# A change to a kernel

A Trainium2 kernel in raw Bass for eight cores. Each change is traced through the code before it is run; then its result is given, and at the end why.

## The inputs

The reference program's inputs, by name, type and shape, before any split over the cores:

~~~text
x: float32 [4, 128, 64, 160]
L0_conv_w1: float32 [128, 128]
L0_conv_b1: float32 [128]
L0_conv_g1: float32 [128]
L0_conv_be1: float32 [128]
L0_conv_m1: float32 [128]
L0_conv_v1: float32 [128]
L0_conv_off_w: float32 [27, 256, 3, 3]
L0_conv_off_b: float32 [27]
L0_conv_dcn_w: float32 [128, 128, 3, 3]
L0_conv_dcn_b: float32 [128]
L0_conv_g2: float32 [128]
L0_conv_be2: float32 [128]
L0_conv_m2: float32 [128]
L0_conv_v2: float32 [128]
L1_conv_kernel_td: float32 [128, 1, 9, 128]
L1_conv_kernel_dt: float32 [128, 1, 9, 128]
L1_conv_kernel_lr: float32 [128, 1, 9, 128]
L1_conv_kernel_rl: float32 [128, 1, 9, 128]
~~~

## The kernel

This version passes the check below. Parts that the changes do not touch are left out, as marked.

~~~python
from contextlib import ExitStack
import numpy as np
import concourse.bass as bass
from concourse import mybir
F32 = mybir.dt.float32
I32 = mybir.dt.int32
U32 = mybir.dt.uint32
ALU = mybir.AluOpType
ACT = mybir.ActivationFunctionType
B, C, H, W = 4, 128, 64, 160
P = 128
CORES = 8
CORE_OF_IMAGE = (0, 2, 4, 6)
WP = W + 2
PADDED = (H + 2) * WP + 2
TAPS = 9
CORNERS = 4
PATCH = CORNERS * C
TABLE_W = W + 2
TABLE_ROWS = (H + 2) * TABLE_W
TR, TC = 4, 32
BLOCKS, JT = H // TR, W // TC
TILES = BLOCKS * JT
OFFS = 3 * TAPS
KX = 3
STRIDE = 32
SLOTS = 3
GROUP_TAPS = 3
PAIRED_TAPS = 6
BLEND_SLOTS = 3
QUAD = 4
QUADS = TILES // QUAD
INSIDE_SLOTS = 3
FLIPS = 3
FLIP_ROWS = TR + 2
FEAT_ROWS = 16
SP = 4
SW = W + 2 * SP
COL = H + 2 * SP
V_STEPS, H_STEPS = H - 1, W - 1
CUT_FIRST, CUT_STEPS = 100, 11
EPS = 1e-5
STATS = H // 2
N_CONST = 2 * P + JT * 2 * TAPS + OFFS
assert TR * TC == P and C == P and JT * TAPS <= P
def shape_constants():
    c = np.zeros((P, N_CONST), np.float32)
    c[:, 0:P] = np.eye(P, dtype=np.float32)
    c[:, P:2 * P] = np.kron(np.eye(C // 4), np.full((4, 4), 0.25))
    p, tap = np.arange(P), np.arange(TAPS)
    at = np.zeros((P, JT, 2, TAPS), np.float32)
    at[:, :, 0, :] = (p // TC)[:, None, None] + (tap // 3 - 1)
    at[:, :, 1, :] = (p % TC)[:, None, None] + (np.arange(JT) * TC)[None, :, None] + (tap % 3 - 1)
    c[:, 2 * P:N_CONST - OFFS] = at.reshape(P, -1)
    for kx in range(KX):
        c[kx * STRIDE:kx * STRIDE + OFFS, N_CONST - OFFS:] = np.eye(OFFS, dtype=np.float32)
    return c
def feat_units(b):
    return range(0, 3) if b == 0 else range(2 * b + 1, min(2 * b + 3, H // 2))
def first_fill(b):
    return sum(len(feat_units(k)) + 2 for k in range(b))
def build(nc, x, xflip, table, consts, params, w1t, offw, offb, dcnw, sweepw, out):
    with ExitStack() as ctx:
        def sb(name, shape, dt=F32):
            return ctx.enter_context(nc.sbuf_tensor(name, shape, dt))
        def sem(name):
            return ctx.enter_context(nc.semaphore(name))
        cst = sb("cst", [P, N_CONST])
        ident, avg4 = cst[:, 0:P], cst[:, P:2 * P]
# ... lines 70 to 79 left out
        inv1, inv2, c1, c2 = (bn[:, k:k + 1] for k in (2, 3, 4, 5))
# ... lines 81 to 87 left out
        img = sb("img", [P, H, W])
        flip = sb("flip", [P, FLIPS, FLIP_ROWS * WP])
        featx = sb("featx", [P, (FEAT_ROWS + 2) * WP])
# ... lines 91 to 103 left out
        wts = sb("wts", [P, 2, JT, TAPS, CORNERS])
        inside = sb("inside", [P, P])
# ... lines 106 to 110 left out
        corners = big[:, 0:blend_at].rearrange("p (s k c n) -> p s k c n", s=SLOTS, k=TAPS, c=CORNERS)
        blend = big[:, blend_at:samp_at].rearrange("p (s k n) -> p s k n", s=BLEND_SLOTS, k=TAPS)
        samp = big[:, samp_at:samp_at + 2 * samp_size].rearrange("p (q k i n) -> p q k i n", q=2, k=TAPS, i=QUAD)
        dcn_mean = big[:, samp_at:samp_at + JT * P].rearrange("p (j n) -> p j n", j=JT)
        out_cols = big[:, 0:W * H].rearrange("p (w h) -> p w h", h=H)
        sweep_w = big[:, 2 * slot_size:3 * slot_size].rearrange("p (s k o) -> p s k o", s=4, o=C)
        state = big[:, blend_at:blend_at + H * SW].rearrange("p (h w) -> p h w", w=SW)
        assert W * H <= 2 * slot_size + 2 * TAPS * C and TILES % SLOTS == 2 and (TILES - 3) % SLOTS == 2
        pre = sb("pre", [P, QUAD, TR, TC])
        col = sb("col", [P, 2, COL])
        def bank(name):
            return ctx.enter_context(nc.psum_tensor(name, [P, 512], F32))
        turned = [bank(f"turned{u}") for u in range(3)]
        pacc = [bank(f"pacc{u}") for u in range(2)]
        pconv = [bank(f"pconv{u}") for u in range(2)]
        poff = bank("poff")
        psmall, pinside = pacc[1], poff[:, 2 * P:3 * P]
        const_in = sem("const_in")
        w1_in = sem("w1_in")
        offw_in = sem("offw_in")
# ... lines 131 to 147 left out
        mean_kept = sem("mean_kept")
# ... lines 149 to 151 left out
        conv_mm = sem("conv_mm")
        conv_kept = sem("conv_kept")
        off_mm = sem("off_mm")
        calc = sem("calc")
        off_ready = sem("off_ready")
        mask_ready = sem("mask_ready")
        idx_ready = sem("idx_ready")
        wts_ready = sem("wts_ready")
        inside_ready = sem("inside_ready")
        inside_mm = sem("inside_mm")
        inside_kept = sem("inside_kept")
        fetched = [[sem(f"fetched{s}_{u}") for u in range(3)] for s in range(SLOTS)]
        scaled = sem("scaled")
        mixed = sem("mixed")
        blended = sem("blended")
        turn_mm = sem("turn_mm")
        samp_ready = sem("samp_ready")
        acc_mm = sem("acc_mm")
        acc_done = sem("acc_done")
        pre_ready = sem("pre_ready")
        inv2_ready = sem("inv2_ready")
        mid_ready = sem("mid_ready")
        pads_zero = sem("pads_zero")
# ... lines 175 to 181 left out
        out_saved = sem("out_saved")
        def quad_runs(q):
            runs = []
            for i in range(QUAD):
                b, j = tile_at(QUAD * q + i)
                if runs and runs[-1][2] == b:
                    runs[-1][1] = i + 1
                else:
                    runs.append([i, i + 1, b, j])
            return runs
        def tile_at(t):
            return divmod(t, JT)
        def pixels(image, t):
            b, j = tile_at(t)
            return image[:, b * TR:(b + 1) * TR, j * TC:(j + 1) * TC]
        def padded_rows(a, r0, r1):
            return a[:, r0 * WP:r1 * WP].rearrange("p (r w) -> p r w", w=WP)[:, :, 1:1 + W]
        def feat_bank(b, n):
            return turned[n] if b == 0 else pconv[n % 2]
        cuts = [*range(W, 16, -16), 16, 4, 0]
        stores = [(lo, hi) for hi, lo in zip(cuts, cuts[1:])]
        def row_of(sweep, t):
            return t + 1 if sweep == 0 else H - 2 - t
        def row_part(n, part):
            cut = CUT_FIRST - SP * (n % CUT_STEPS)
            return (0, cut) if part == 0 else (cut, W)
        def parts_needed(n, part):
            return 2 * n if part or n % CUT_STEPS == 0 else 2 * n - 1
        def col_of(sweep, t):
            return t + 1 if sweep == 2 else W - 2 - t
# ... lines 212 to 215 left out
        def _(sp):
            for b in range(BLOCKS):
                sp.dma_start(img[:, b * TR:(b + 1) * TR, :], x[:, b * TR:(b + 1) * TR, :]).then_inc(x_in[b], 16)
                if b == 0:
                    sp.dma_start(cst[:], consts).then_inc(const_in, 16)
                    sp.dma_start(prm[:], params).then_inc(const_in, 16)
                    sp.dma_start(offb_sb[:], offb.partition_broadcast(P)).then_inc(const_in, 16)
            sp.dma_start(w1_sb[:], w1t).then_inc(w1_in, 16)
            for b in range(BLOCKS):
                if b >= FLIPS:
                    sp.wait_ge(conv_mm, first_fill(b - FLIPS + 1))
                sp.dma_start(flip[:, b % FLIPS, :], xflip[:, b * TR * WP:(b * TR + FLIP_ROWS) * WP]).then_inc(flip_in[b], 16)
                if b == 0:
                    sp.dma_start(offw_sb[:], offw).then_inc(offw_in, 16)
                if b == 1:
                    sp.dma_start(dcn_sb[:], dcnw).then_inc(dcn_in, 16)
            sp.wait_ge(blended, TILES - SLOTS + 1)
            sp.wait_ge(fetched[(TILES - 1) % SLOTS][2], 16 * GROUP_TAPS * ((TILES - 1) // SLOTS + 1))
            for s in range(4):
                sp.dma_start(sweep_w[:, s], sweepw[:, s]).then_inc(sweep_w_in[s], 16)
            for n, (lo, hi) in enumerate(stores):
                sp.wait_ge(out_ready, W - lo)
                sp.dma_start(out[:, lo:hi, :], out_cols[:, lo:hi, :]).then_inc(out_saved, 16)
            sp.wait_ge(out_saved, 16 * len(stores))
        @block.gpsimd
        def _(pool):
            pool.memset(featx[:], 0.0).then_inc(zeroed, 1)
            for t in range(TILES):
                b, j = tile_at(t)
                s = t % SLOTS
                if j == 0:
                    pool.wait_ge(idx_ready, b + 1)
                if t >= SLOTS:
                    pool.wait_ge(blended, t - SLOTS + 1)
                for k in range(TAPS):
                    pool.indirect_dma_start(
                        out=corners[:, s, k].rearrange("p c n -> p (c n)"), out_offset=None, in_=table,
                        in_offset=bass.IndirectOffsetOnAxis(ap=idx[:, b % 2, j, k:k + 1], axis=0)).then_inc(fetched[s][k // GROUP_TAPS], 16)
            pool.wait_ge(acc_mm, QUADS)
            pool.memset(state[:, :, 0:SP], 0.0).then_inc(pads_zero, 1)
            pool.memset(state[:, :, SP + W:SW], 0.0).then_inc(pads_zero, 1)
            pool.wait_ge(mid_ready, QUADS)
            for n in range(W):
                w = W - 1 - n
                pool.wait_ge(col_ready, H_STEPS + 1 + n)
                pool.tensor_tensor(out_cols[:, w, :], img[:, :, w], col[:, (H_STEPS + n) % 2, SP:SP + H], ALU.add).then_inc(out_ready, 1)
        @block.tensor
        def _(pe):
            def group_average(n):
                for k in range(2):
                    pe.wait_ge(gn_step, 5 * n + 1 + 2 * k)
                    src = mv[:, 0:1] if k == 0 else dev[:, 1:2]
                    pe.matmul(psmall[:, k:k + 1], avg4, src, start=True, stop=True).then_inc(avg_mm, 1)
            def feats(b):
                n = first_fill(b)
                for i, unit in enumerate(feat_units(b)):
                    if b:
                        pe.wait_ge(conv_kept, n + i - 1)
                    pe.matmul(feat_bank(b, n + i)[:, 0:2 * W], w1r[:], img[:, 2 * unit:2 * unit + 2, :].rearrange("p r w -> p (r w)"),
                              start=True, stop=True).then_inc(conv_mm, 1)
            def offset_half(b, i, sources=(0, 1)):
                n = first_fill(b) + len(feat_units(b)) + i
                if 0 in sources:
                    pe.wait_ge(flip_ready, b + 1)
                if 1 in sources:
                    pe.wait_ge(conv_kept, n - i)
                for k in range(6):
                    if k // 3 in sources:
                        at = (2 * i + k % 3) * WP
                        if k < 3:
                            rows = flip[:, b % FLIPS, at:at + 2 * WP]
                        else:
                            at += b * TR % FEAT_ROWS * WP
                            rows = featx[:, at:at + 2 * WP]
                        mm = pe.matmul(pconv[n % 2][0:KX * STRIDE, 0:2 * WP], offw_sb[:, k, :], rows,
                                       start=(k == 0), stop=(k == 5))
                if 1 in sources:
                    mm.then_inc(conv_mm, 1)
            def keep_clock_up(n):
                for _ in range(n):
                    pe.matmul(poff[:, 0:2 * P], ident, cst[:, 0:2 * P], start=True, stop=True)
            def offsets(b):
                pe.wait_ge(conv_kept, first_fill(b + 1))
                if b:
                    pe.wait_ge(inside_kept, b)
                for j in range(JT):
                    mm = pe.matmul(poff[:, j * OFFS:(j + 1) * OFFS], ysb[0:KX * STRIDE, j].rearrange("p r c -> p (r c)"),
                                   sum_kx, start=True, stop=True)
                mm.then_inc(off_mm, 1)
            def turn_inside(b):
                pe.wait_ge(inside_ready, b + 1)
                pe.transpose(pinside, inside[:], ident).then_inc(inside_mm, 1)
            def turn(t):
                pe.wait_ge(blended, t + 1)
                if t:
                    pe.wait_ge(samp_ready, t)
                else:
                    pe.wait_ge(mean_ready, 2)
                for k in range(TAPS):
                    u, i = divmod(k, GROUP_TAPS)
                    mm = pe.transpose(turned[u][:, i * P:(i + 1) * P], blend[:, t % BLEND_SLOTS, k, :], ident)
                mm.then_inc(turn_mm, 1)
            def product(q):
                acc = pacc[q % 2]
                if q >= 2:
                    pe.wait_ge(pre_ready, q - 1)
                for i in range(QUAD):
                    b, j = tile_at(QUAD * q + i)
                    if i == 0 or j == 0:
                        pe.wait_ge(inside_kept, b + 1)
                    pe.matmul(acc[:, i * P:(i + 1) * P], mean_w[:, j, :], inside_t[:, b % INSIDE_SLOTS, :], start=(i == 0), stop=False)
                for i0, i1, b, j in quad_runs(q):
                    row = b * TR % FEAT_ROWS + 1
                    rows = padded_rows(featx, row, row + TR)[:, :, j * TC:(j + i1 - i0) * TC]
                    pe.matmul(acc[:, i0 * P:i1 * P], ident, rows.rearrange("p r (j c) -> p j r c", c=TC), start=False, stop=False)
                pe.wait_ge(samp_ready, QUAD * (q + 1))
                for k in range(TAPS):
                    mm = pe.matmul(acc[:], dcn_sb[:, k, :], samp[:, q % 2, k].rearrange("p i n -> p (i n)"),
                                   start=False, stop=(k == TAPS - 1))
                mm.then_inc(acc_mm, 1)
            pe.wait_ge(const_in, 48)
            pe.wait_ge(x_in[BLOCKS - 8], 16)
            keep_clock_up(10)
            group_average(0)
            pe.wait_ge(norm_ready, 1)
            pe.wait_ge(w1_in, 16)
            pe.matmul(psmall[:, 2:3], w1_sb[:], norm[:, 0, 1:2], start=True, stop=True).then_inc(c1_mm, 1)
            pe.wait_ge(w1_scaled, 1)
            feats(0)
# ... lines 345 to 352 left out
            for k in range(TAPS):
                mm = pe.matmul(psmall[:, 4 + k:5 + k], dcn_sb[:, k, :], norm[:, 0, 1:2], start=True, stop=True)
            mm.then_inc(mean_mm, 1)
            pe.wait_ge(mean_kept, 1 + JT)
            for j in range(JT):
                mm = pe.transpose(turned[j // 4][:, (j % 4) * P:(j % 4 + 1) * P], dcn_mean[:, j, :], ident)
            mm.then_inc(mean_turned, 1)
            turn_inside(0)
            feats(1)
            offset_half(1, 0)
            offset_half(1, 1)
            pe.wait_ge(dcn_scaled, 1)
            for t in range(TILES + 1):
                b, j = tile_at(t)
                if t < TILES:
                    turn(t)
                if b + 1 < BLOCKS:
                    if b and j == 0:
                        offset_half(b + 1, 1)
                    if j == 0:
                        offsets(b + 1)
                    if j == 2:
                        turn_inside(b + 1)
                if b + 2 < BLOCKS:
                    if j == JT - 2:
                        feats(b + 2)
                    if j == JT - 1:
                        offset_half(b + 2, 0)
                if t >= QUAD and t % QUAD == 0:
                    product(t // QUAD - 1)
            keep_clock_up(4)
            group_average(1)
            keep_clock_up(2)
            pe.wait_ge(pads_zero, 2)
            pe.wait_ge(state_norm, 1)
            for sweep in range(2):
                pe.wait_ge(sweep_w_in[sweep], 16)
                for t in range(V_STEPS):
                    n = sweep * V_STEPS + t
                    prev = row_of(sweep, t - 1)
                    for part in range(2):
# ... lines 394 to 396 left out
                        for k in range(TAPS):
                            for half in (slice(0, C // 2), slice(C // 2, C)):
                                mm = pe.matmul(turned[part][half, 0:hi - lo], sweep_w[:, sweep, k, half],
                                               state[:, prev, lo + k:hi + k], start=(k == 0), stop=(k == TAPS - 1))
                        mm.then_inc(row_mm, 1)
            for sweep in range(2, 4):
                pe.wait_ge(sweep_w_in[sweep], 16)
                for t in range(H_STEPS):
                    n = (sweep - 2) * H_STEPS + t
                    pe.wait_ge(col_ready, n + 1)
                    for k in range(TAPS):
                        for half in (slice(0, C // 2), slice(C // 2, C)):
                            mm = pe.matmul(turned[n % 2][half, 0:H], sweep_w[:, sweep, k, half], col[:, n % 2, k:k + H],
                                           start=(k == 0), stop=(k == TAPS - 1))
                    mm.then_inc(col_mm, 1)
                    pe.matmul(pacc[0][0:C // 2, 0:P], ident[:, 0:C // 2], ident, start=True, stop=True)
        @block.scalar
        def _(act):
            def root(n):
                act.wait_ge(gn_step, 5 * n + 4)
                act.activation(dev[:, 3:4], dev[:, 2:3], ACT.Sqrt).then_inc(gn_root, 1)
            def normalize_flip(b):
                rows = padded_rows(flip[:, b % FLIPS], 1 if b == 0 else 0, FLIP_ROWS - (1 if b == BLOCKS - 1 else 0))
                act.wait_ge(flip_in[b], 16)
                act.activation(rows, rows, ACT.Identity, bias=norm[:, 0, 1:2], scale=norm[:, 0, 0:1]).then_inc(flip_ready, 1)
            def keep_feats(b):
                n = first_fill(b)
                for i, unit in enumerate(feat_units(b)):
                    act.wait_ge(conv_mm, n + i + 1)
                    bank = feat_bank(b, n + i)[:, 0:2 * W].rearrange("p (r w) -> p r w", w=W)
                    r = 2 * unit + 1
                    copies = [(r % FEAT_ROWS, 0, 2)]
                    if (r + 1) % FEAT_ROWS == 0 and r + 1 < H:
                        copies.append((0, 1, 2))
                    if r % FEAT_ROWS == 1 and r > 1:
                        copies.append((FEAT_ROWS + 1, 0, 1))
                    for row, k0, k1 in copies:
                        op = act.activation(padded_rows(featx, row, row + k1 - k0), bank[:, k0:k1, :],
                                            ACT.Identity, bias=c1n[:], scale=inv1)
                    op.then_inc(conv_kept, 1)
            def keep_half(b, i):
                n = first_fill(b) + len(feat_units(b)) + i
                if b:
                    act.wait_ge(off_mm, b)
                act.wait_ge(conv_mm, n + 1)
                for kx in range(KX):
                    part = slice(kx * STRIDE, (kx + 1) * STRIDE)
                    rows = pconv[n % 2][part, 0:2 * WP].rearrange("p (r w) -> p r w", w=WP)[:, :, kx:kx + W]
                    op = act.copy(ysb[part, :, 2 * i:2 * i + 2, :].rearrange("p j r c -> p r j c"),
                                  rows.rearrange("p r (j c) -> p r j c", c=TC))
                op.then_inc(conv_kept, 1)
            def masks(b):
                act.wait_ge(off_ready, b + 1)
                if b:
                    act.wait_ge(inside_ready, b)
                act.activation(mask[:], off[:, :, 2 * TAPS:OFFS], ACT.Sigmoid).then_inc(mask_ready, 1)
            def keep_inside(b):
                act.wait_ge(inside_mm, b + 1)
                act.copy(inside_t[:, b % INSIDE_SLOTS, :], pinside).then_inc(inside_kept, 1)
            def scale_corners(t):
                b, j = tile_at(t)
                s = t % SLOTS
                if j == 0:
                    act.wait_ge(wts_ready, b + 1)
                for u in range(3):
                    act.wait_ge(fetched[s][u], 16 * GROUP_TAPS * (t // SLOTS + 1))
                    for k in range(GROUP_TAPS * u, GROUP_TAPS * (u + 1)):
                        for c in range(2 if k < PAIRED_TAPS else 1):
                            op = act.activation(corners[:, s, k, c, :], corners[:, s, k, c, :], ACT.Copy,
                                                scale=wts[:, b % 2, j, k, c:c + 1])
                op.then_inc(scaled, 1)
            def keep_samples(t):
                q, i = divmod(t, QUAD)
                act.wait_ge(turn_mm, t + 1)
                if i == 0 and q >= 2:
                    act.wait_ge(acc_mm, q - 1)
                for u in range(3):
                    op = act.copy(samp[:, q % 2, GROUP_TAPS * u:GROUP_TAPS * (u + 1), i, :],
                                  turned[u][:, 0:GROUP_TAPS * P].rearrange("p (k n) -> p k n", n=P))
                op.then_inc(samp_ready, 1)
            def batch_norm(q):
                act.wait_ge(acc_mm, q + 1)
                if q:
                    act.wait_ge(mid_ready, q)
                act.activation(pre[:].rearrange("p i r w -> p (i r w)"), pacc[q % 2][:], ACT.Relu, bias=c2).then_inc(pre_ready, 1)
            act.wait_ge(bn_step, 1)
            act.activation(bn[:, 6:8], bn[:, 0:2], ACT.Sqrt).then_inc(bn_root, 1)
            root(0)
# ... lines 485 to 493 left out
            for u in range(2):
                n = min(4, JT - 4 * u)
                act.copy(mean_w[:, 4 * u:4 * u + n, :].rearrange("p j o -> p (j o)"), turned[u][:, 0:n * P]).then_inc(mean_ready, 1)
            keep_inside(0)
            normalize_flip(1)
            keep_feats(1)
            keep_half(1, 0)
            keep_half(1, 1)
            for t in range(TILES + 4):
                b, j = tile_at(t)
                if t < TILES:
                    scale_corners(t)
                if 1 <= t <= TILES:
                    keep_samples(t - 1)
                if b and b + 1 < BLOCKS:
                    if j == 0:
                        keep_feats(b + 1)
                    if j == 1:
                        keep_half(b + 1, 0)
                        keep_half(b + 1, 1)
                if b + 1 < BLOCKS:
                    if j == 2:
                        masks(b + 1)
                    if j == JT - 1:
                        keep_inside(b + 1)
                if t >= 7 and t % QUAD == 3:
                    batch_norm(t // QUAD - 1)
                if b + 2 < BLOCKS and j == JT - 2:
                    normalize_flip(b + 2)
            root(1)
            act.wait_ge(norm_ready, 2)
            for r0, r1 in norm_rows:
                act.activation(state[:, r0:r1, SP:SP + W], img[:, r0:r1, :], ACT.Identity,
                               bias=norm[:, 1, 1:2], scale=norm[:, 1, 0:1]).then_inc(state_norm, 1)
            for t in range(H_STEPS):
                act.wait_ge(col_ready, t + 2)
                act.copy(state[:, :, SP + col_of(2, t)], col[:, (t + 1) % 2, SP:SP + H]).then_inc(col_kept, 1)
        @block.vector
        def _(dve):
            def group_norm(n):
                s0 = 5 * n
                dve.wait_ge(stats_done, BLOCKS * (n + 1))
                dve.bn_aggr(mv[:], stat[:].rearrange("p n s -> p (n s)")).then_inc(gn_step, 1)
                dve.wait_ge(gn_step, s0 + 1)
                dve.wait_ge(avg_mm, 2 * n + 1)
                dve.tensor_tensor(dev[:, 0:1], mv[:, 0:1], psmall[:, 0:1], ALU.subtract).then_inc(gn_step, 1)
                dve.wait_ge(gn_step, s0 + 2)
                dve.scalar_tensor_tensor(out=dev[:, 1:2], in0=dev[:, 0:1], scalar=dev[:, 0:1], in1=mv[:, 1:2],
                                         op0=ALU.mult, op1=ALU.add).then_inc(gn_step, 1)
                dve.wait_ge(avg_mm, 2 * n + 2)
                dve.tensor_scalar(dev[:, 2:3], psmall[:, 1:2], EPS, None, ALU.add).then_inc(gn_step, 1)
                dve.wait_ge(gn_root, n + 1)
                dve.reciprocal(norm[:, n, 0:1], dev[:, 3:4]).then_inc(gn_step, 1)
                dve.wait_ge(gn_step, s0 + 5)
                dve.scalar_tensor_tensor(out=norm[:, n, 1:2], in0=psmall[:, 0:1], scalar=-1.0, in1=norm[:, n, 0:1],
                                         op0=ALU.mult, op1=ALU.mult).then_inc(norm_ready, 1)
            links = [0]
            def link(op):
                links[0] += 1
                op.then_inc(calc, 1)
                dve.wait_ge(calc, links[0])
            ys, xs = slice(0, TAPS), slice(TAPS, 2 * TAPS)
            def row_numbers(b):
                y0 = float(b * TR)
                dve.wait_ge(off_mm, b + 1)
                link(dve.tensor_tensor(off[:], poff[:, 0:JT * OFFS].rearrange("p (j n) -> p j n", j=JT), base[:], ALU.add))
                dve.tensor_scalar(off[:, :, ys], off[:, :, ys], -1.0 - y0, H - y0, ALU.max, ALU.min)
                dve.tensor_scalar(off[:, :, xs], off[:, :, xs], -1.0, float(W), ALU.max, ALU.min).then_inc(off_ready, 1)
            def row_floors(b):
                dve.wait_ge(off_ready, b + 1)
                at = off[:, :, 0:2 * TAPS]
                link(dve.tensor_copy(fl_i[:], at))
                link(dve.tensor_copy(fl[:], fl_i[:]))
                link(dve.tensor_tensor(gt[:], fl[:], at, ALU.is_gt))
                link(dve.tensor_tensor(fl[:], fl[:], gt[:], ALU.subtract))
                dve.tensor_tensor(frac[:], at, fl[:], ALU.subtract)
                link(dve.scalar_tensor_tensor(out=row_no[:], in0=fl[:, :, ys], scalar=float(TABLE_W), in1=fl[:, :, xs],
                                              op0=ALU.mult, op1=ALU.add))
                dve.tensor_scalar(idx[:, b % 2], row_no[:], float((b * TR + 1) * TABLE_W + 1), None, ALU.add).then_inc(idx_ready, 1)
            def patch_weights(b):
                dve.wait_ge(mask_ready, b + 1)
                w = wts[:, b % 2]
                fy, fx = frac[:, :, ys], frac[:, :, xs]
                link(dve.tensor_tensor(wa[:], fx, mask[:], ALU.mult))
                link(dve.tensor_tensor(wb[:], mask[:], wa[:], ALU.subtract))
                dve.tensor_tensor(w[:, :, :, 3], fy, wa[:], ALU.mult)
                link(dve.tensor_tensor(w[:, :, :, 1], fy, wb[:], ALU.mult))
                dve.tensor_tensor(w[:, :, :, 2], wa[:], w[:, :, :, 3], ALU.subtract)
                dve.tensor_tensor(w[:, :, :, 0], wb[:], w[:, :, :, 1], ALU.subtract).then_inc(wts_ready, 1)
            def inside_weights(b):
                y0 = float(b * TR)
                if b:
                    dve.wait_ge(inside_mm, b)
                dve.tensor_scalar(low[:, :, ys], off[:, :, ys], -1.0, H - y0, ALU.mult, ALU.add)
                link(dve.tensor_scalar(low[:, :, xs], off[:, :, xs], -1.0, float(W), ALU.mult, ALU.add))
                dve.scalar_tensor_tensor(out=gt[:, :, ys], in0=off[:, :, ys], scalar=1.0 + y0, in1=low[:, :, ys], op0=ALU.add, op1=ALU.min)
                link(dve.scalar_tensor_tensor(out=gt[:, :, xs], in0=off[:, :, xs], scalar=1.0, in1=low[:, :, xs], op0=ALU.add, op1=ALU.min))
                link(dve.scalar_tensor_tensor(out=low[:, :, ys], in0=gt[:, :, ys], scalar=1.0, in1=mask[:], op0=ALU.min, op1=ALU.mult))
                dve.scalar_tensor_tensor(out=inside[:, 0:JT * TAPS].rearrange("p (j k) -> p j k", j=JT), in0=gt[:, :, xs], scalar=1.0,
                                         in1=low[:, :, ys], op0=ALU.min, op1=ALU.mult).then_inc(inside_ready, 1)
            def add_corner(t, c):
                b, j = tile_at(t)
                slot = corners[:, t % SLOTS]
                if c == 1:
                    dve.wait_ge(scaled, t + 1)
                    dve.tensor_tensor(slot[:, 0:PAIRED_TAPS, 0, :], slot[:, 0:PAIRED_TAPS, 0, :], slot[:, 0:PAIRED_TAPS, 1, :], ALU.add)
                else:
                    dve.wait_ge(mixed, 2 * t + c - 1)
                if c == CORNERS - 1 and t >= BLEND_SLOTS:
                    dve.wait_ge(turn_mm, t - BLEND_SLOTS + 1)
                for k in range(PAIRED_TAPS if c == 1 else 0, TAPS):
                    op = dve.scalar_tensor_tensor(out=blend[:, t % BLEND_SLOTS, k] if c == CORNERS - 1 else slot[:, k, 0, :],
                                                  in0=slot[:, k, c, :], scalar=wts[:, b % 2, j, k, c:c + 1], in1=slot[:, k, 0, :],
                                                  op0=ALU.mult, op1=ALU.add)
                op.then_inc(blended if c == CORNERS - 1 else mixed, 1)
            def finish_quad(q):
                dve.wait_ge(pre_ready, q + 1)
                for i0, i1, b, j in quad_runs(q):
                    here = img[:, b * TR:(b + 1) * TR, j * TC:(j + i1 - i0) * TC].rearrange("p r (j c) -> p j r c", c=TC)
                    op = dve.tensor_tensor(here, here, pre[:, i0:i1], ALU.add)
                op.then_inc(mid_ready, 1)
            def block_stats(b):
                for i in range(2):
                    n = 2 * b + i
                    op = dve.bn_stats(stat[:, n, :], img[:, 2 * n:2 * n + 2, :].rearrange("p r w -> p (r w)"))
                op.then_inc(stats_done, 1)
            dve.memset(ones[:], 1.0)
            dve.memset(inside[:], 0.0)
            dve.memset(dcn_mean[:], 0.0)
            dve.memset(col[:], 0.0).then_inc(zeroed, 1)
            dve.wait_ge(const_in, 48)
            pr = prm[:].rearrange("p (l v) -> p l v", v=5)
            dve.tensor_scalar(bn[:, 0:2], pr[:, :, 4], EPS, None, ALU.add).then_inc(bn_step, 1)
            dve.wait_ge(bn_root, 1)
            dve.reciprocal(bn[:, 0:2], bn[:, 6:8]).then_inc(bn_step, 1)
# ... lines 629 to 632 left out
            for l in range(2):
                dve.scalar_tensor_tensor(out=bn[:, 4 + l:5 + l], in0=bn[:, 6 + l:7 + l], scalar=bn[:, 2 + l:3 + l],
                                         in1=pr[:, l, 2:3], op0=ALU.mult, op1=ALU.add).then_inc(bn_step, 1)
            dve.tensor_copy(base[:], offb_sb[:].unsqueeze(1).to_broadcast([P, JT, OFFS])).then_inc(bn_step, 1)
            dve.wait_ge(bn_step, 6)
            dve.tensor_tensor(base[:, :, 0:2 * TAPS], base[:, :, 0:2 * TAPS], pixel_yx, ALU.add).then_inc(bn_step, 1)
            dve.wait_ge(bn_step, 7)
            dve.tensor_scalar(inv2_diag[:], ident, inv2, None, ALU.mult).then_inc(inv2_ready, 1)
            for b in range(BLOCKS):
                dve.wait_ge(x_in[b], 16)
# ... lines 643 to 645 left out
            dve.wait_ge(w1_in, 16)
            dve.tensor_scalar(w1r[:], w1_sb[:], norm[:, 0, 0:1], None, ALU.mult).then_inc(w1_scaled, 1)
            dve.wait_ge(c1_mm, 1)
            dve.scalar_tensor_tensor(out=c1n[:], in0=psmall[:, 2:3], scalar=inv1, in1=c1, op0=ALU.mult, op1=ALU.add).then_inc(c1_ready, 1)
            row_numbers(0)
            row_floors(0)
# ... lines 652 to 654 left out
            dve.scalar_tensor_tensor(out=dcn_sb[:], in0=dcn_sb[:], scalar=norm[:, 0, 0:1],
                                     in1=psmall[:, P:2 * P].unsqueeze(1).to_broadcast([P, TAPS, C]),
                                     op0=ALU.mult, op1=ALU.mult).then_inc(dcn_scaled, 1)
            dve.tensor_scalar(mean_w[:, 0, 0:TAPS], psmall[:, 4:4 + TAPS], inv2, None, ALU.mult).then_inc(mean_kept, 1)
            dve.wait_ge(mean_kept, 1)
            for j in range(JT):
                dve.tensor_copy(dcn_mean[:, j, j * TAPS:(j + 1) * TAPS], mean_w[:, 0, 0:TAPS]).then_inc(mean_kept, 1)
            for t in range(TILES + 5):
                b, j = tile_at(t)
                if t < TILES:
                    add_corner(t, 1)
                if t >= 2 * QUAD and t % QUAD == 0:
                    finish_quad(t // QUAD - 2)
                if b + 1 < BLOCKS:
                    if j == 1:
                        row_numbers(b + 1)
                    if j == 2:
                        patch_weights(b + 1)
                if t < TILES:
                    add_corner(t, 2)
                if b + 1 < BLOCKS:
                    if j == 1:
                        row_floors(b + 1)
                    if j == 2:
                        inside_weights(b + 1)
                if t < TILES:
                    add_corner(t, 3)
                if 2 <= b < BLOCKS and j == 3:
                    dve.wait_ge(mid_ready, (JT * (b - 1) - 1) // QUAD + 1)
                    block_stats(b - 2)
                if b == BLOCKS - 4 and j == 3:
                    dve.memset(featx[:, (FEAT_ROWS + 1) * WP:(FEAT_ROWS + 2) * WP], 0.0)
            dve.wait_ge(mid_ready, QUADS)
            block_stats(BLOCKS - 2)
            block_stats(BLOCKS - 1)
            group_norm(1)
            for sweep in range(2):
                for t in range(V_STEPS):
                    n = sweep * V_STEPS + t
                    if sweep == 0 and row_of(sweep, t) in norm_waits:
                        dve.wait_ge(state_norm, norm_waits[row_of(sweep, t)])
                    for part in range(2):
# ... lines 697 to 699 left out
                        dve.scalar_tensor_tensor(out=row, in0=turned[part][:, 0:hi - lo], scalar=0.0, in1=row,
                                                 op0=ALU.max, op1=ALU.add).then_inc(row_ready, 1)
            dve.wait_ge(row_ready, 4 * V_STEPS)
            dve.tensor_copy(col[:, 0, SP:SP + H], state[:, :, SP]).then_inc(col_ready, 1)
# ... lines 704 to 716 left out
def patches(image):
    full = np.zeros((H + 3, W + 3, C), np.float32)
    full[1:1 + H, 1:1 + W] = image.transpose(1, 2, 0)
    rows = [full[dy:dy + H + 2, dx:dx + W + 2] for dx in range(2) for dy in range(2)]
    return np.concatenate(rows, -1).reshape(TABLE_ROWS, PATCH)
def kernel(x, L0_conv_w1, L0_conv_b1, L0_conv_g1, L0_conv_be1, L0_conv_m1, L0_conv_v1, L0_conv_off_w, L0_conv_off_b,
# ... lines 723 to 753 left out
    def given(name):
        a = used[0][f"in_{name}"]
        return nc.dram_tensor(f"in_{name}", a.shape, mybir.dt.from_np(a.dtype), kind="ExternalInput").ap()
    args = [given(n) for n in ("x", "xflip", "table", "consts", "params", "w1t", "offw", "offb", "dcnw", "sweepw")]
    out = nc.dram_tensor("out_0", (C, W, H), F32, kind="ExternalOutput").ap()
# ... lines 759 to 762 left out
~~~

## The check

Each version is built for the chip and then run in the instruction-level simulator with its race detector on. The run must end, and the outputs must be finite and agree with the reference within bounds. A version can fail by a data race, a semaphore race, a deadlock, NaN or inf, wrong values, a read of memory that it has not written, or a refusal by the build. The simulator fills memory that was never written with NaN and refuses most reads of bytes that still belong to an earlier tile.

## Change 1, to the kernel above

~~~diff
--- before.py
+++ after.py
@@ -26,14 +26,19 @@
 STRIDE = 32
 SLOTS = 3
 GROUP_TAPS = 3
-PAIRED_TAPS = 6
-BLEND_SLOTS = 3
+BANK_TAPS = 4
+TURN_BANKS = 5
+ACT_CORNERS = 2
+BLEND_SLOTS = 2
 QUAD = 4
+FREE_AT = 2 * WP + 8
 QUADS = TILES // QUAD
 INSIDE_SLOTS = 3
 FLIPS = 3
 FLIP_ROWS = TR + 2
-FEAT_ROWS = 16
+FEAT_ROWS = 20
+ZERO_ROW = (H // 4 - 1) * 4 % FEAT_ROWS + 5
+BIAS_ROW = 5 * 9
 SP = 4
 SW = W + 2 * SP
 COL = H + 2 * SP
@@ -42,6 +47,7 @@
 EPS = 1e-5
 STATS = H // 2
 N_CONST = 2 * P + JT * 2 * TAPS + OFFS
+assert ZERO_ROW == (H + 1) % FEAT_ROWS and BIAS_ROW == JT * TAPS
 assert TR * TC == P and C == P and JT * TAPS <= P
 def shape_constants():
     c = np.zeros((P, N_CONST), np.float32)
@@ -116,15 +122,13 @@
         sweep_w = big[:, 2 * slot_size:3 * slot_size].rearrange("p (s k o) -> p s k o", s=4, o=C)
         state = big[:, blend_at:blend_at + H * SW].rearrange("p (h w) -> p h w", w=SW)
         assert W * H <= 2 * slot_size + 2 * TAPS * C and TILES % SLOTS == 2 and (TILES - 3) % SLOTS == 2
-        pre = sb("pre", [P, QUAD, TR, TC])
         col = sb("col", [P, 2, COL])
         def bank(name):
             return ctx.enter_context(nc.psum_tensor(name, [P, 512], F32))
-        turned = [bank(f"turned{u}") for u in range(3)]
-        pacc = [bank(f"pacc{u}") for u in range(2)]
+        turned = [bank(f"turned{u}") for u in range(5)]
+        pacc = bank("pacc")
         pconv = [bank(f"pconv{u}") for u in range(2)]
-        poff = bank("poff")
-        psmall, pinside = pacc[1], poff[:, 2 * P:3 * P]
+        psmall, poff, pinside = turned[4], pconv[0][:, FREE_AT:FREE_AT + JT * OFFS], pconv[1][:, FREE_AT:FREE_AT + P]
         const_in = sem("const_in")
         w1_in = sem("w1_in")
         offw_in = sem("offw_in")
@@ -167,8 +171,6 @@
         turn_mm = sem("turn_mm")
         samp_ready = sem("samp_ready")
         acc_mm = sem("acc_mm")
-        acc_done = sem("acc_done")
-        pre_ready = sem("pre_ready")
         inv2_ready = sem("inv2_ready")
         mid_ready = sem("mid_ready")
         pads_zero = sem("pads_zero")
@@ -198,6 +200,17 @@
             return a[:, r0 * WP:r1 * WP].rearrange("p (r w) -> p r w", w=WP)[:, :, 1:1 + W]
         def feat_bank(b, n):
             return turned[n] if b == 0 else pconv[n % 2]
+        def banks_full(t):
+            return max(0, (t + 1) * TAPS // BANK_TAPS)
+        def bank_runs(m):
+            runs = []
+            for n in range(BANK_TAPS):
+                t, k = divmod(m * BANK_TAPS + n, TAPS)
+                if runs and runs[-1][2] == t:
+                    runs[-1][1] = n + 1
+                else:
+                    runs.append([n, n + 1, t, k])
+            return runs
         cuts = [*range(W, 16, -16), 16, 4, 0]
         stores = [(lo, hi) for hi, lo in zip(cuts, cuts[1:])]
         def row_of(sweep, t):
@@ -271,6 +284,10 @@
                 for i, unit in enumerate(feat_units(b)):
                     if b:
                         pe.wait_ge(conv_kept, n + i - 1)
+                        if (n + i) % 2:
+                            pe.wait_ge(inside_kept, b - 1)
+                        else:
+                            pe.wait_ge(off_ready, b)
                     pe.matmul(feat_bank(b, n + i)[:, 0:2 * W], w1r[:], img[:, 2 * unit:2 * unit + 2, :].rearrange("p r w -> p (r w)"),
                               start=True, stop=True).then_inc(conv_mm, 1)
             def offset_half(b, i, sources=(0, 1)):
@@ -293,32 +310,31 @@
                     mm.then_inc(conv_mm, 1)
             def keep_clock_up(n):
                 for _ in range(n):
-                    pe.matmul(poff[:, 0:2 * P], ident, cst[:, 0:2 * P], start=True, stop=True)
+                    pe.matmul(turned[3][:, 0:2 * P], ident, cst[:, 0:2 * P], start=True, stop=True)
             def offsets(b):
                 pe.wait_ge(conv_kept, first_fill(b + 1))
-                if b:
-                    pe.wait_ge(inside_kept, b)
                 for j in range(JT):
                     mm = pe.matmul(poff[:, j * OFFS:(j + 1) * OFFS], ysb[0:KX * STRIDE, j].rearrange("p r c -> p (r c)"),
                                    sum_kx, start=True, stop=True)
                 mm.then_inc(off_mm, 1)
             def turn_inside(b):
+                pe.wait_ge(conv_kept, first_fill(min(b + 2, BLOCKS)))
                 pe.wait_ge(inside_ready, b + 1)
                 pe.transpose(pinside, inside[:], ident).then_inc(inside_mm, 1)
             def turn(t):
                 pe.wait_ge(blended, t + 1)
-                if t:
-                    pe.wait_ge(samp_ready, t)
-                else:
+                if t == 0:
                     pe.wait_ge(mean_ready, 2)
                 for k in range(TAPS):
-                    u, i = divmod(k, GROUP_TAPS)
-                    mm = pe.transpose(turned[u][:, i * P:(i + 1) * P], blend[:, t % BLEND_SLOTS, k, :], ident)
+                    m, n = divmod(t * TAPS + k, BANK_TAPS)
+                    if m >= TURN_BANKS and (k == 0 or n == 0):
+                        pe.wait_ge(samp_ready, m - TURN_BANKS + 1)
+                    mm = pe.transpose(turned[m % TURN_BANKS][:, n * P:(n + 1) * P], blend[:, t % BLEND_SLOTS, k, :], ident)
                 mm.then_inc(turn_mm, 1)
             def product(q):
-                acc = pacc[q % 2]
-                if q >= 2:
-                    pe.wait_ge(pre_ready, q - 1)
+                acc = pacc
+                if q:
+                    pe.wait_ge(mid_ready, q)
                 for i in range(QUAD):
                     b, j = tile_at(QUAD * q + i)
                     if i == 0 or j == 0:
@@ -328,7 +344,7 @@
                     row = b * TR % FEAT_ROWS + 1
                     rows = padded_rows(featx, row, row + TR)[:, :, j * TC:(j + i1 - i0) * TC]
                     pe.matmul(acc[:, i0 * P:i1 * P], ident, rows.rearrange("p r (j c) -> p j r c", c=TC), start=False, stop=False)
-                pe.wait_ge(samp_ready, QUAD * (q + 1))
+                pe.wait_ge(samp_ready, banks_full(QUAD * (q + 1) - 1))
                 for k in range(TAPS):
                     mm = pe.matmul(acc[:], dcn_sb[:, k, :], samp[:, q % 2, k].rearrange("p i n -> p (i n)"),
                                    start=False, stop=(k == TAPS - 1))
@@ -353,33 +369,30 @@
             for k in range(TAPS):
                 mm = pe.matmul(psmall[:, 4 + k:5 + k], dcn_sb[:, k, :], norm[:, 0, 1:2], start=True, stop=True)
             mm.then_inc(mean_mm, 1)
-            pe.wait_ge(mean_kept, 1 + JT)
+            pe.wait_ge(mean_kept, 2 + JT)
             for j in range(JT):
                 mm = pe.transpose(turned[j // 4][:, (j % 4) * P:(j % 4 + 1) * P], dcn_mean[:, j, :], ident)
             mm.then_inc(mean_turned, 1)
-            turn_inside(0)
             feats(1)
             offset_half(1, 0)
             offset_half(1, 1)
             pe.wait_ge(dcn_scaled, 1)
-            for t in range(TILES + 1):
+            for t in range(TILES + 2):
                 b, j = tile_at(t)
                 if t < TILES:
                     turn(t)
-                if b + 1 < BLOCKS:
-                    if b and j == 0:
-                        offset_half(b + 1, 1)
-                    if j == 0:
+                if t > QUAD and t % QUAD == 1:
+                    product((t - 1) // QUAD - 1)
+                if b < BLOCKS and j == 0:
+                    if b + 1 < BLOCKS:
                         offsets(b + 1)
-                    if j == 2:
-                        turn_inside(b + 1)
+                    turn_inside(b)
                 if b + 2 < BLOCKS:
-                    if j == JT - 2:
+                    if j == 1:
                         feats(b + 2)
-                    if j == JT - 1:
+                    if j == 3:
                         offset_half(b + 2, 0)
-                if t >= QUAD and t % QUAD == 0:
-                    product(t // QUAD - 1)
+                        offset_half(b + 2, 1)
             keep_clock_up(4)
             group_average(1)
             keep_clock_up(2)
@@ -409,7 +422,7 @@
                             mm = pe.matmul(turned[n % 2][half, 0:H], sweep_w[:, sweep, k, half], col[:, n % 2, k:k + H],
                                            start=(k == 0), stop=(k == TAPS - 1))
                     mm.then_inc(col_mm, 1)
-                    pe.matmul(pacc[0][0:C // 2, 0:P], ident[:, 0:C // 2], ident, start=True, stop=True)
+                    pe.matmul(pacc[0:C // 2, 0:P], ident[:, 0:C // 2], ident, start=True, stop=True)
         @block.scalar
         def _(act):
             def root(n):
@@ -461,24 +474,20 @@
                 for u in range(3):
                     act.wait_ge(fetched[s][u], 16 * GROUP_TAPS * (t // SLOTS + 1))
                     for k in range(GROUP_TAPS * u, GROUP_TAPS * (u + 1)):
-                        for c in range(2 if k < PAIRED_TAPS else 1):
-                            op = act.activation(corners[:, s, k, c, :], corners[:, s, k, c, :], ACT.Copy,
-                                                scale=wts[:, b % 2, j, k, c:c + 1])
+                        for c in range(ACT_CORNERS):
+                            op = act.activation(corners[:, s, k, c, :], corners[:, s, k, c, :], ACT.Copy, scale=wts[:, b % 2, j, k, c:c + 1])
                 op.then_inc(scaled, 1)
             def keep_samples(t):
+                act.wait_ge(turn_mm, t + 1)
                 q, i = divmod(t, QUAD)
-                act.wait_ge(turn_mm, t + 1)
                 if i == 0 and q >= 2:
                     act.wait_ge(acc_mm, q - 1)
-                for u in range(3):
-                    op = act.copy(samp[:, q % 2, GROUP_TAPS * u:GROUP_TAPS * (u + 1), i, :],
-                                  turned[u][:, 0:GROUP_TAPS * P].rearrange("p (k n) -> p k n", n=P))
-                op.then_inc(samp_ready, 1)
-            def batch_norm(q):
-                act.wait_ge(acc_mm, q + 1)
-                if q:
-                    act.wait_ge(mid_ready, q)
-                act.activation(pre[:].rearrange("p i r w -> p (i r w)"), pacc[q % 2][:], ACT.Relu, bias=c2).then_inc(pre_ready, 1)
+                for m in range(banks_full(t - 1), banks_full(t)):
+                    for n0, n1, tile, k in bank_runs(m):
+                        half, i = tile // QUAD % 2, tile % QUAD
+                        op = act.copy(samp[:, half, k:k + n1 - n0, i, :],
+                                      turned[m % TURN_BANKS][:, n0 * P:n1 * P].rearrange("p (k n) -> p k n", n=P))
+                    op.then_inc(samp_ready, 1)
             act.wait_ge(bn_step, 1)
             act.activation(bn[:, 6:8], bn[:, 0:2], ACT.Sqrt).then_inc(bn_root, 1)
             root(0)
@@ -494,32 +503,28 @@
             for u in range(2):
                 n = min(4, JT - 4 * u)
                 act.copy(mean_w[:, 4 * u:4 * u + n, :].rearrange("p j o -> p (j o)"), turned[u][:, 0:n * P]).then_inc(mean_ready, 1)
-            keep_inside(0)
             normalize_flip(1)
             keep_feats(1)
             keep_half(1, 0)
             keep_half(1, 1)
-            for t in range(TILES + 4):
+            for t in range(TILES + 2):
                 b, j = tile_at(t)
                 if t < TILES:
                     scale_corners(t)
-                if 1 <= t <= TILES:
-                    keep_samples(t - 1)
-                if b and b + 1 < BLOCKS:
-                    if j == 0:
-                        keep_feats(b + 1)
-                    if j == 1:
-                        keep_half(b + 1, 0)
-                        keep_half(b + 1, 1)
-                if b + 1 < BLOCKS:
+                if b + 1 < BLOCKS and j == 3:
+                    masks(b + 1)
+                if t >= 2:
+                    keep_samples(t - 2)
+                if b and j == 0 and b + 1 < BLOCKS:
+                    keep_half(b + 1, 0)
+                    keep_half(b + 1, 1)
+                if b < BLOCKS and j == 2:
+                    keep_inside(b)
+                if b + 2 < BLOCKS:
                     if j == 2:
-                        masks(b + 1)
-                    if j == JT - 1:
-                        keep_inside(b + 1)
-                if t >= 7 and t % QUAD == 3:
-                    batch_norm(t // QUAD - 1)
-                if b + 2 < BLOCKS and j == JT - 2:
-                    normalize_flip(b + 2)
+                        normalize_flip(b + 2)
+                    if j == 3:
+                        keep_feats(b + 2)
             root(1)
             act.wait_ge(norm_ready, 2)
             for r0, r1 in norm_rows:
@@ -591,26 +596,30 @@
                 link(dve.scalar_tensor_tensor(out=low[:, :, ys], in0=gt[:, :, ys], scalar=1.0, in1=mask[:], op0=ALU.min, op1=ALU.mult))
                 dve.scalar_tensor_tensor(out=inside[:, 0:JT * TAPS].rearrange("p (j k) -> p j k", j=JT), in0=gt[:, :, xs], scalar=1.0,
                                          in1=low[:, :, ys], op0=ALU.min, op1=ALU.mult).then_inc(inside_ready, 1)
-            def add_corner(t, c):
+            def weigh(t):
                 b, j = tile_at(t)
-                slot = corners[:, t % SLOTS]
-                if c == 1:
-                    dve.wait_ge(scaled, t + 1)
-                    dve.tensor_tensor(slot[:, 0:PAIRED_TAPS, 0, :], slot[:, 0:PAIRED_TAPS, 0, :], slot[:, 0:PAIRED_TAPS, 1, :], ALU.add)
-                else:
-                    dve.wait_ge(mixed, 2 * t + c - 1)
-                if c == CORNERS - 1 and t >= BLEND_SLOTS:
+                s = t % SLOTS
+                if j == 0:
+                    dve.wait_ge(wts_ready, b + 1)
+                for u in range(3):
+                    dve.wait_ge(fetched[s][u], 16 * GROUP_TAPS * (t // SLOTS + 1))
+                    for k in range(GROUP_TAPS * u, GROUP_TAPS * (u + 1)):
+                        for c in range(ACT_CORNERS, CORNERS):
+                            op = dve.tensor_scalar(corners[:, s, k, c, :], corners[:, s, k, c, :], wts[:, b % 2, j, k, c:c + 1], None, ALU.mult)
+                op.then_inc(mixed, 1)
+            def add_corners(t):
+                dve.wait_ge(scaled, t + 1)
+                dve.wait_ge(mixed, t + 1)
+                if t >= BLEND_SLOTS:
                     dve.wait_ge(turn_mm, t - BLEND_SLOTS + 1)
-                for k in range(PAIRED_TAPS if c == 1 else 0, TAPS):
-                    op = dve.scalar_tensor_tensor(out=blend[:, t % BLEND_SLOTS, k] if c == CORNERS - 1 else slot[:, k, 0, :],
-                                                  in0=slot[:, k, c, :], scalar=wts[:, b % 2, j, k, c:c + 1], in1=slot[:, k, 0, :],
-                                                  op0=ALU.mult, op1=ALU.add)
-                op.then_inc(blended if c == CORNERS - 1 else mixed, 1)
+                dve.tensor_reduce(blend[:, t % BLEND_SLOTS], corners[:, t % SLOTS].rearrange("p k c n -> p k n c"),
+                                  mybir.AxisListType.X, ALU.add).then_inc(blended, 1)
             def finish_quad(q):
-                dve.wait_ge(pre_ready, q + 1)
-                for i0, i1, b, j in quad_runs(q):
-                    here = img[:, b * TR:(b + 1) * TR, j * TC:(j + i1 - i0) * TC].rearrange("p r (j c) -> p j r c", c=TC)
-                    op = dve.tensor_tensor(here, here, pre[:, i0:i1], ALU.add)
+                dve.wait_ge(acc_mm, q + 1)
+                for i in range(QUAD):
+                    here = pixels(img, QUAD * q + i)
+                    acc = pacc[:, i * P:(i + 1) * P].rearrange("p (r c) -> p r c", c=TC)
+                    op = dve.scalar_tensor_tensor(out=here, in0=acc, scalar=0.0, in1=here, op0=ALU.max, op1=ALU.add)
                 op.then_inc(mid_ready, 1)
             def block_stats(b):
                 for i in range(2):
@@ -618,7 +627,8 @@
                     op = dve.bn_stats(stat[:, n, :], img[:, 2 * n:2 * n + 2, :].rearrange("p r w -> p (r w)"))
                 op.then_inc(stats_done, 1)
             dve.memset(ones[:], 1.0)
-            dve.memset(inside[:], 0.0)
+            dve.memset(inside[:, BIAS_ROW:BIAS_ROW + 1], 1.0)
+            dve.memset(inside[:, BIAS_ROW + 1:], 0.0)
             dve.memset(dcn_mean[:], 0.0)
             dve.memset(col[:], 0.0).then_inc(zeroed, 1)
             dve.wait_ge(const_in, 48)
@@ -659,31 +669,27 @@
             dve.wait_ge(mean_kept, 1)
             for j in range(JT):
                 dve.tensor_copy(dcn_mean[:, j, j * TAPS:(j + 1) * TAPS], mean_w[:, 0, 0:TAPS]).then_inc(mean_kept, 1)
+            dve.tensor_copy(dcn_mean[:, :, BIAS_ROW:BIAS_ROW + 1], c2.unsqueeze(1).to_broadcast([P, JT, 1])).then_inc(mean_kept, 1)
             for t in range(TILES + 5):
                 b, j = tile_at(t)
                 if t < TILES:
-                    add_corner(t, 1)
+                    weigh(t)
                 if t >= 2 * QUAD and t % QUAD == 0:
                     finish_quad(t // QUAD - 2)
                 if b + 1 < BLOCKS:
-                    if j == 1:
+                    if j == 2:
                         row_numbers(b + 1)
-                    if j == 2:
-                        patch_weights(b + 1)
+                        row_floors(b + 1)
+                if b == BLOCKS - 3 and j == JT - 1:
+                    dve.memset(featx[:, ZERO_ROW * WP:(ZERO_ROW + 1) * WP], 0.0)
                 if t < TILES:
-                    add_corner(t, 2)
-                if b + 1 < BLOCKS:
-                    if j == 1:
-                        row_floors(b + 1)
-                    if j == 2:
-                        inside_weights(b + 1)
-                if t < TILES:
-                    add_corner(t, 3)
+                    add_corners(t)
+                if b + 1 < BLOCKS and j == 3:
+                    patch_weights(b + 1)
+                    inside_weights(b + 1)
                 if 2 <= b < BLOCKS and j == 3:
                     dve.wait_ge(mid_ready, (JT * (b - 1) - 1) // QUAD + 1)
                     block_stats(b - 2)
-                if b == BLOCKS - 4 and j == 3:
-                    dve.memset(featx[:, (FEAT_ROWS + 1) * WP:(FEAT_ROWS + 2) * WP], 0.0)
             dve.wait_ge(mid_ready, QUADS)
             block_stats(BLOCKS - 2)
             block_stats(BLOCKS - 1)
~~~

### Trace

1. Hunks in order.
- Constants: TURN_BANKS 5, BLEND_SLOTS 2, FREE_AT = 332, FEAT_ROWS 20, ZERO_ROW, BIAS_ROW 45.
- PSUM: `turned` has 5 banks, `pacc` 1, `pconv` 2. `psmall` is turned[4]; `poff` and `pinside` are columns of pconv[0] and pconv[1]. `pre`, `pre_ready` and `acc_done` go.
- `banks_full`, `bank_runs`: turned taps are packed four to a bank.
- PE: waits in `feats`, `turn_inside`, `turn`, `product`; the loop is reordered, with both `offset_half(b+2)` at j == 3.
- ACT: two corners per tap, samples copied per bank, `batch_norm` removed.
- DVE: `weigh`, `add_corners`, `finish_quad` from `pacc`, a bias column, and the `featx` zero row at b == BLOCKS - 3, j == JT - 1.

2. Sizes. BLOCKS = 16, JT = 5, TILES = 80, QUADS = 20. `poff` spans columns 332..466 and `pinside` 332..459, inside 512. Banks: 5 + 1 + 2 = 8. ZERO_ROW = 60 % 20 + 5 = 5 and (H+1) % 20 = 5, so the assert holds. `featx` grows by 2592 bytes per partition; the third blend slot (4608) and `pre` (2048) go, so space shrinks.

3. Does the bias still arrive once? `dcn_mean[:, :, 45]` holds c2, the transpose puts it in row 45 of each `mean_w[:, j]`, and `inside` column 45 is 1.0. Each pixel's product adds c2 once. `mean_kept` reaches 1 + 5 + 1 = 7, which PE awaits as `2 + JT`. `inside_weights` writes only columns 0..44, so the constant survives.

4. Can `poff` in pconv[0] meet a PE write during the DVE read? For middle blocks first_fill(b) = 5 + 4(b-1) is odd, so the second feature fill goes to pconv[0] and waits `off_ready, b`, which follows row_numbers(b-1). Block 15 has one unit: first_fill(15) = 61, pconv[1] only. Then offset_half(15, 0) is fill 62, in pconv[0], with no direct `off_ready` wait. It does wait `conv_kept` 62. That increment comes from keep_feats(15) at ACT t = 68, after `masks(14)`, whose line `act.wait_ge(off_ready, b + 1)` demands 15. The chain closes it.

5. Can `pinside` be overwritten before ACT reads it? In middle blocks feats(b+1) waited `inside_kept, b`. For the last, turn_inside(15) at t = 75, no feats(16) exists. product(17) at t = 73 covers tiles 68..71; tile 70 is block 14, j = 0, so `pe.wait_ge(inside_kept, b + 1)` demands 15 first. Closed.

6. Turn banks. At t = 0, banks 0, 1 and one quarter of 2 are written; `mean_ready` 2 covers turned[0..1]. Bank 4 is `psmall`, first reused at tile 1, k = 7; PE awaited `dcn_scaled` and `mean_kept` before the loop, after the printed reads. At t = 4, tap 44 opens bank 11 and waits `samp_ready` 7. Six banks are full after tile 2, so keep_samples(3) is needed, at ACT loop 5. That waits `turn_mm` 4, already given by turn(3), and scale_corners(5) depends on blends through tile 2. No cycle there. Quads align: 36 taps are 9 banks, so no bank spans two halves of `samp`.

7. Do `product` and `finish_quad` deadlock? DVE t = 8 runs finish_quad(0), waiting product(0) at PE t = 5, which wants `samp_ready` 9 from ACT loop 5. All precede DVE t = 8. product(1) at t = 9 wants `mid_ready` 1, given at DVE t = 8. The last is product(19) at t = 81, with `samp_ready` banks_full(79) = 180. Single-bank `pacc` is guarded both ways. feats(b+2) at PE 5b+1 waits on ACT loop 5b+2 and DVE 5b+2; those need only turn(5b) and earlier plus offsets(b+1). Closed.

8. New operands. `tensor_reduce` gets [P, 9, 128, 4] reduced along the free dimension in fp32, which VectorE does. `finish_quad` has one PSUM input (`pacc`) and one SBUF input, within the limit of one PSUM tensor the Trainium skill's PSUM page gives. `weigh` covers corners 2 and 3, ACT 0 and 1; `scaled` and `mixed` are both awaited before the reduce.

9. The `featx` ring. `offset_half(b, i)` starts at row 2i + k % 3 + (4b % 20) and takes two rows, reaching 16 + 2 + 2 + 1 = 21 of 22. For b = 15 the base is 0; i = 1 with k = 5 takes rows 4 and 5. Slot 5 must be the zero row, padded row 65. Its previous content is padded row 45, features written for block 10. Overwrites by keep_feats(b+2) at ACT 5b+3 follow `conv_mm` from PE 5b+1, after the products of block b-2, issued by t = 5b-1. Those close.

10. Who zeroes slot 5, and when? `if b == BLOCKS - 3 and j == JT - 1: dve.memset(featx[:, ZERO_ROW * WP:(ZERO_ROW + 1) * WP], 0.0)` means b = 13, j = 4: DVE t = 69, after weigh(69) and before add_corners(69). It carries no increment. The reader is offset_half(15, 1), issued under `if j == 3` with b + 2 = 15: PE t = 68. The reader sits one trip earlier than the writer.

11. Does some wait of PE reach DVE t = 69 before that read? turn(68) waits `blended` 69, given by add_corners(68), before the memset. Its last tap, 620, opens bank 155 and waits `samp_ready` 151, from keep_samples(67) at ACT loop 69. That follows scale_corners(69), whose fetch needs `blended` 67. offset_half waits `flip_ready` 16 (ACT t = 67) and `conv_kept` 62 (keep_feats(15), ACT t = 68, after off_ready 15 from DVE t = 67). None depends on DVE t = 69.

12. Is the opposite order enforced instead? Before the memset, DVE passes finish_quad(15) at t = 68, wanting product(15) at PE t = 65; add_corners(68), `turn_mm` 67; inside_weights(14), `inside_mm` 14; and the fetches of tile 69. None follows offset_half(15, 1). The 00-overview page of the Trainium skill says engines run in parallel and synchronise only through semaphores, so write and read of slot 5 are unordered. The previous content's readers, product(14) included, are ordered by finish_quad(15), so the conflict is with offset_half(15, 1) alone.

13. Forecast. The buffers, banks and counts traced elsewhere close. The zero row moved to DVE trip 69, while its reader runs on PE trip 68 with no semaphore between them. If PE goes first, stale features of padded row 45 also enter the last block's offsets, but the unordered pair exists on any schedule and the race detector should report it before values are compared. The left-out prologue lines do not bear on this pair.

Verdict before the run: it fails with a data race (chance of passing: 4 in 100).

### Result

The version failed with a data race.

~~~text
RaceCondition: Single-core race (core 0)
READ(featx) without proper synchronization with prior op WRITE(featx) which is DVE instruction #1810, but this READ is only synchronized with DVE instructions through #1777.
Prior Instruction I-21067 : DVE Memset out=[dt.float32@featx_set+810:[[3564, 128], [1, 162]]] mode=Const constant=0 
Current Instruction I-4411 :  PE Matmult out=[dt.float32@pconv1_set:[[512, 96], [1, 324]]] in=[dt.float32@featx_set+648:[[3564, 128], [1, 324]], dt.float32@offw_sb_set+480:[[576, 128], [1, 96]]] start_tensor_calc=False stop_tensor_calc=True tile_size=(128, 128) tile_position=(0, 0)  update:S[conv_mm]++1
~~~

## Trying a fix

Step 10 found it: memset of featx row 5 (offset 810, #1810) sits at DVE trip 69; `offset_half(15, 1)`, reading from offset 648 into pconv1, runs on PE trip 68, synchronized only through #1777. The zeroing must follow `product(14)` and precede a `blended` count awaited by trip 68.

~~~diff
--- before.py
+++ after.py
@@ -681,5 +681,5 @@
                         row_numbers(b + 1)
                         row_floors(b + 1)
-                if b == BLOCKS - 3 and j == JT - 1:
+                if b == BLOCKS - 4 and j == JT - 1:
                     dve.memset(featx[:, ZERO_ROW * WP:(ZERO_ROW + 1) * WP], 0.0)
                 if t < TILES:
~~~

The memset moves to DVE trip 64. There `finish_quad(14)` first waits for `acc_mm` 15, covering the last product that reads padded row 45. `add_corners(64)` then raises `blended` to 65, and `turn(68)` waits for 69, so the row is zero before the read. No later `keep_feats` writes slot 5. No count, wait or size changes. The remaining risk is a second fault in the tail or the values, which the first run did not reach. Chance of passing: 88 in 100.

The patched version passed the check.

The run confirms the cure: the memset now stands in DVE trip 64, after `finish_quad(14)`, and `blended` 65 covers it; the patched version was not run on a chip. It adds no wait and gives up only the change's block for the memset; no other printed place needs mending. "must [...] precede a `blended` count" is too strict: any increment on a DVE compute instruction after the memset that PE awaits before the read, directly or through another engine's increment, would do.

## Why change 1 failed

The deciding rule, from the Trainium skill's overview page, is that engines synchronise only through semaphores. Before the change, a similar memset, of another row, stood in DVE trip 63, and its reader in PE trip 70, behind `blended` 71. A chip is exposed too: if PE reads first, stale row 45 enters the last offsets (not run).

The trace in hindsight. The forecast was right, and by the real cause, which steps 10 and 11 give.

Step 7 is false in a detail: "those need only turn(5b) and earlier plus offsets(b+1)". `feats(b + 2)` can wait `inside_kept` b + 1, from `keep_inside(b)`, which waits `inside_mm` b + 1 from `turn_inside(b)`, issued at PE trip 5b after `offsets(b+1)`. No cycle follows, since that too precedes trip 5b + 1.

Step 6 is also short by one tile: "scale_corners(5) depends on blends through tile 2". `scale_corners(5)` also waits `wts_ready` 2, which `patch_weights(1)` gives at DVE trip 3 after `add_corners(3)`, so it depends on blends through tile 3. No cycle follows, since `add_corners(3)` waits only `turn_mm` 2 of PE's turns, which precedes `turn(4)`.

Step 2's "so space shrinks" rests on the left-out sizing of `big`. The patched version differs from the failing one only in the memset's trip, so in the simulator the doubts on banks, bias, counts and deadlock are settled.

To carry over. When a compute write without its own increment, or its reader, is moved, find the last increment on a compute instruction or a drain of the writer's engine that the reader has awaited, directly or through another engine, and check that the write stands before it.
